# A change to a kernel

A Trainium2 kernel in raw Bass. Each change is traced through the code before it is run; then its result is given, and at the end why.

## The inputs

The reference program's inputs, by name, type and shape:

~~~text
x: float32 [4, 512, 512]
ctx_512: float32 [4, 512, 128]
L0_xattn_W0: float32 [8, 128, 64]
L0_xattn_a_self0: float32 [8, 64]
L0_xattn_a_neigh0: float32 [8, 64]
L0_xattn_b0: float32 [8, 64]
L0_xattn_W1: float32 [8, 512, 64]
L0_xattn_a_self1: float32 [8, 64]
L0_xattn_a_neigh1: float32 [8, 64]
L0_xattn_b1: float32 [8, 64]
L0_ffn_gate_w: float32 [64, 512]
L0_ffn_gate_up_proj: float32 [64, 512, 384]
L0_ffn_down_proj: float32 [64, 192, 512]
L0_ffn_shared_gate_w: float32 [384, 512]
L0_ffn_shared_up_w: float32 [384, 512]
L0_ffn_shared_down_w: float32 [512, 384]
~~~

## The kernel

This version passes the check below. Parts that the changes do not touch are left out, as marked.

~~~python
from contextlib import ExitStack
import concourse.bass as bass
import concourse.mybir as mybir
F32 = mybir.dt.float32
U32 = mybir.dt.uint32
I32 = mybir.dt.int32
F16 = mybir.dt.float16
ALU = mybir.AluOpType
ACT = mybir.ActivationFunctionType
AX_X = mybir.AxisListType.X
P = 128
B, N, D = 4, 512, 512
FIN, H, O = 128, 8, 64
T = B * N
NT = T // P
TB = N // P
KC = D // P
E, TOPK, CAP = 64, 6, 128
I = 192
IH = I // 2
REST = I - P
PAIRS = E // 2
HALF = D // 2
SI = 2 * I
SC = SI // P
ROW = D + E
EPS = 1e-5
LRELU = 0.2
MASK_VAL = -1e10
U = 6
UP2 = U // 2
GX = 8
YB = 8
LAST = 6
EARLY = 5
LATE = 8
EXP_FLOOR = -87.336
SLO = 8
SHI = CAP // SLO
AWAY = 64
EG = E // 8
ROUND = 12582912.0
FORCE_GENERAL = False
def due(value):
    return not (isinstance(value, int) and value <= 0)
def turns(engine, n):
    yield 0
    with engine.Fori(1, n) as i:
        yield i
class Kernel:
    pass
def allocate(nc, ctx, k):
    def sb(name, shape, dt=F32):
        return ctx.enter_context(nc.sbuf_tensor(name, shape, dt))
    k.x = sb("x", [P, NT, D])
    k.ident = sb("ident", [P, P])
    k.ones = sb("ones", [P, P])
    k.flag = sb("flag", [1, 1], I32)
    k.gateT = sb("gateT", [P, KC, E])
    k.upT = sb("upT", [P, KC, 2 * SI])
    k.downT = sb("downT", [P, SC, D])
# ... lines 62 to 73 left out
    k.psum = [ctx.enter_context(nc.psum_tensor(f"bank{i}", [P, 512], F32)) for i in range(8)]
def main_block(nc, k, a):
    with ExitStack() as ctx:
        def sb(name, shape, dt=F32):
            return ctx.enter_context(nc.sbuf_tensor(name, shape, dt))
        def sem(name):
            return ctx.enter_context(nc.semaphore(name))
        with ExitStack() as early:
            def er(name, shape, dt=F32):
                return early.enter_context(nc.sbuf_tensor(name, shape, dt))
# ... lines 84 to 87 left out
            absw1 = er("absw1", [P, H, KC, O], F16)
        xnT = sb("xnT", [P, KC, T])
        top = sb("top", [P, NT, 8])
        top_ix = sb("top_ix", [P, NT, 8], U32)
# ... lines 92 to 109 left out
        with ExitStack() as early:
            square = early.enter_context(nc.sbuf_tensor("square", [P, 2, D], F16))
        sg = sb("sg", [P, 2, N])
        shid0 = sb("shid0", [P, SC, N])
        with ExitStack() as first:
            def at(name, shape, dt=F32):
                return first.enter_context(nc.sbuf_tensor(name, shape, dt))
# ... lines 117 to 119 left out
            ctxT = at("ctxT", [P, 2, N])
            h1T = at("h1T", [P, 2, KC, N])
            ex1 = at("ex1", [P, 2, N])
            s2 = at("s2", [P, 2, H * O])
            ex2 = at("ex2", [P, 2, H * O])
            feat = at("feat", [P, TB, H * O])
            picked = at("picked", [P, TB, H * O])
            with ExitStack() as early:
                nodes = early.enter_context(nc.sbuf_tensor("nodes", [P, NT, FIN], F32))
            rest_hi = at("rest_hi", [P, EG, SHI, 8], F16)
            rest_lo = at("rest_lo", [P, SLO, E], F16)
            cross = at("cross", [P, EG, SLO, 8], F16)
            cross2 = at("cross2", [P, EG, SLO, 8], F16)
            wts = at("wts", [P, 2, TB, E])
            below = at("below", [P, TB, E])
            lgT = at("lgT", [E, N])
            ex = at("ex", [P, TB, E])
            topc = at("topc", [P, TB])
            esum = at("esum", [P, TB])
            rsum = at("rsum", [P, TB])
            key = at("key", [P, TB, E + 2])
            ktop = at("ktop", [P, TB, 8])
            krep = at("krep", [P, TB, E + 2])
            sel = at("sel", [P, NT, E], F16)
            seen = at("seen", [P, B, E], F16)
            part = at("part", [P, 2, E], F16)
            hi = at("hi", [P, TB, E], F16)
            lo = at("lo", [P, TB, E], F16)
            ones_hi = at("ones_hi", [P, TB, EG, SHI, 8], F16)
            ones_lo = at("ones_lo", [P, TB, SLO, E], F16)
            rest = at("rest", [P, E], F16)
# ... lines 151 to 204 left out
        LGS, RPOS, RFIN, LIST = (slice(0, 256), slice(256, 512)), slice(256, 320), slice(320, 384), slice(384, 448)
        POS, TBL, RTB, ST = bank[0], bank[7], bank[3], bank[5]
        RANKS = [(bank[0], bank[4])[b % 2][:, LGS[b % 2]] for b in range(B)]
        CS = (bank[0], bank[7])
        UP = bank[1:3]
        GT, GU, DN = bank[5:7], (bank[0], bank[7]), (bank[4], bank[3])
        wt = []
        for c in range(KC):
            wt.append(([gate_raw[:, :].rearrange("e (p c) -> e c p", c=KC)[:, c, :]], E, k.gateT[:, c, :]))
        for c in range(KC):
            for g in range(2):
                wt.append(([raw[:, g * SC + s, :].rearrange("q (p c) -> q c p", c=KC)[:, c, :] for s in range(SC)],
                           P, k.upT[:, c, g * SI:(g + 1) * SI]))
        for s in range(SC):
            wt.append(([raw_down[:, c, s * P:(s + 1) * P] for c in range(KC)], P, k.downT[:, s, :]))
        def wt_of(n):
            return range(2 * (n - 2), min(2 * (n - 2) + 2, len(wt))) if 2 <= n < 2 + (len(wt) + 1) // 2 else ()
        xn_of = {10: (0,), 11: (1, 2), 12: (3,), 15: (4, 5)}
        order = [("nodes", 0), ("nodes", 1)]
        for n in range(NT):
            if n % TB == TB - 1 and n // TB + 2 < B:
                order.append(("nodes", n // TB + 2))
            order += [("wt", j) for j in wt_of(n)]
            order += [("xn", m) for m in xn_of.get(n, ())]
            if n == 13:
                order.append(("lg", 0))
        order += [("xn", 6), ("xn", 7), ("lg", 1)]
        order += [("xn", m) for m in range(2 * TB, 3 * TB)] + [("lg", 2)]
        order += [("xn", m) for m in range(3 * TB, 4 * TB)] + [("lg", 3)]
        turn = {what: at_ for at_, what in enumerate(order)}
        units = 10
        def first_unit(e):
            return EARLY + min(e * (units * B - EARLY - LATE) // (E - 2), units * B - EARLY - LATE)
        sums = [a["out"], nc.dram_tensor("odd_sum", (T, D), F32, kind="Internal").ap()]
        def lane(e):
            return e % 2 if e < E - LAST else 0
        def earlier(e):
            return sum(lane(d) == lane(e) for d in range(e))
        in_lane = [sum(lane(e) == j for e in range(E)) for j in range(2)]
        gu_flat = gu_w[:].rearrange("p u c n -> p (u c n)")
        def part_of(j, b):
            if j == 0:
                return gu_flat[:, b * TB * D:(b + 1) * TB * D].rearrange("p (t d) -> p t d", t=TB)
            return xnT[:, :, b * N:(b + 1) * N] if b < B - 1 else y[:, 0:TB, :]
        node_after = {7: 2, 11: 3}
        ahead = [2, 3, 5, 7, 8, 9, 10, 11, 12, 12, 13, 14, 15, 15, 16] + [NT] * 3
        with nc.Block() as block:
            @block.sync
            def _(sp):
                def load_nodes(b):
                    sp.dma_start(nodes[:, b * TB:(b + 1) * TB, :],
                                 a["ctx"][b * N:(b + 1) * N, :].rearrange("(p t) f -> p t f", t=TB)).then_inc(nodes_in[b], 16)
                def load_x(b):
                    sp.dma_start(k.x[:, b * TB:(b + 1) * TB, :],
                                 a["x"][b].rearrange("(p t) d -> p t d", t=TB)).then_inc(x_in[b], 16)
                def store_node(b):
                    sp.wait_ge(node_ready, b + 1)
                    sp.dma_start(a[f"node_dram{b}"].rearrange("(p t) u -> p (t u)", t=TB),
                                 node[:, b * TB:(b + 1) * TB]).then_inc(node_stored[b], 16)
                def store_feat(n):
                    b, t = n // TB, n % TB
                    sp.wait_ge(z2_ready, n + 1)
                    sp.dma_start(a[f"feat_dram{b}"].rearrange("(p t) d -> p t d", t=TB)[:, t, :], feat[:, t, :]).then_inc(feat_out[t], 16)
                def clear(n):
                    if n == 0:
                        sp.wait_ge(zeroed, 1)
                    sp.dma_start(sums[n % 2][n // 2 * 2 * P:(n // 2 + 1) * 2 * P, :].rearrange("(p t) d -> p t d", t=2),
                                 shid0[:, 0:2, :]).then_inc(sums_clear, 16)
                def load_sum(j, b):
                    sp.dma_start(part_of(j, b), sums[j][b * N:(b + 1) * N, :].rearrange("(p t) d -> p t d", t=TB)).then_inc(sum_in[j][b], 16)
                def store_out(b):
                    sp.wait_ge(total_ready, (b + 1) * TB)
                    sp.dma_start(a["out"][b * N:(b + 1) * N, :].rearrange("(p t) d -> p t d", t=TB),
                                 k.x[:, b * TB:(b + 1) * TB, :]).then_inc(out_stored, 16)
                def load_up(e):
                    sp.dma_start(gu_w[:, e % U, :, :], a["gate_up"][e].rearrange("(p c) n -> p c n", c=KC)).then_inc(gu_in[e % U], 16)
                def load_down(q):
                    sp.dma_start(dn_w[:, q % UP2, :, :],
                                 a["down"][2 * q:2 * q + 2].rearrange("v i n -> (v i) n").rearrange("(c p) n -> p c n", p=P)
                                 ).then_inc(dn_in[q % UP2], 16)
# ... lines 285 to 317 left out
                for e in range(U, E):
                    sp.wait_ge(gu_done, e - U + 1)
                    load_up(e)
                    if e % 2 and e // 2 - 1 >= UP2:
                        sp.wait_ge(dn_done, 2 * (e // 2 - 1 - UP2) + 2)
                        load_down(e // 2 - 1)
# ... lines 324 to 340 left out
            def _(pool):
                counted = [0]
                def count(ins):
                    counted[0] += 1
                    ins.then_inc(pch, 1)
                    pool.wait_ge(pch, counted[0])
                count(nc.gpsimd.memset(k.ident[:], 0.0))
                nc.gpsimd.affine_select(out=k.ident[:], in_=k.ident[:], compare_op=ALU.not_equal, fill=1.0,
                                        base=0, pattern=[[-1, P]], channel_multiplier=1)
                nc.gpsimd.memset(k.ones[:], 1.0)
# ... lines 351 to 382 left out
                def node_of_node(b):
                    pool.wait_ge(node_stored[b], 16)
                    for t in range(b * TB, (b + 1) * TB):
                        pool.indirect_dma_start(
                            node2[:, t:t + 1], None, a[f"node_dram{b}"],
                            bass.IndirectOffsetOnAxis(ap=node[:, t:t + 1], axis=0)).then_inc(node2_in[b % 2], 16)
                def pick(b):
                    pool.wait_ge(node2_in[b % 2], 16 * TB * (b // 2 + 1))
                    for t in range(TB):
                        pool.wait_ge(feat_out[t], 16 * (b + 1))
                    if b:
                        pool.wait_ge(x2_ready, b * TB)
                    for t in range(TB):
                        pool.indirect_dma_start(
                            picked[:, t, :], None, a[f"feat_dram{b}"],
                            bass.IndirectOffsetOnAxis(ap=node2[:, b * TB + t:b * TB + t + 1], axis=0)).then_inc(picked_in[t], 16)
                def scale(b):
                    here = slice(b * TB, (b + 1) * TB)
                    pool.wait_ge(var_ready, b + 1)
                    if b >= 2:
                        pool.wait_ge(xn_ready, (b - 1) * TB)
                    count(nc.gpsimd.tensor_tensor(k.rstd[:, here], k.rstd[:, here], k.mhalf[:, here], ALU.pow))
                    nc.gpsimd.tensor_tensor(shift[:, b % 2, :], negmean[:], k.rstd[:, here], ALU.mult).then_inc(rstd_ready, 1)
                def count_seen(b):
                    pool.wait_ge(sel_ready, b + 1)
                    if b:
                        count(nc.gpsimd.tensor_tensor(part[:, 0, :], seen[:, b, :], sel[:, b * TB, :], ALU.add))
                        count(nc.gpsimd.tensor_tensor(part[:, 0, :], part[:, 0, :], sel[:, b * TB + 1, :], ALU.add))
                    else:
                        count(nc.gpsimd.tensor_tensor(part[:, 0, :], sel[:, 0, :], sel[:, 1, :], ALU.add))
                    count(nc.gpsimd.tensor_tensor(part[:, 1, :], sel[:, b * TB + 2, :], sel[:, b * TB + 3, :], ALU.add))
                    nc.gpsimd.tensor_tensor(seen[:, b + 1, :], part[:, 0, :], part[:, 1, :], ALU.add).then_inc(seen_ready, 1)
                    pool.wait_ge(seen_ready, b + 1)
# ... lines 416 to 447 left out
                def scatter(e):
                    pool.wait_ge(y_ready, e + 1)
                    if earlier(e):
                        pool.wait_ge(added[lane(e)], 16 * earlier(e))
                    pool.indirect_dma_start(sums[lane(e)], bass.IndirectOffsetOnAxis(ap=table[:, e:e + 1], axis=0),
                                            y[:, e % YB, :], None, compute_op=ALU.add).then_inc(added[lane(e)], 16)
                def gather(e):
                    if e >= GX:
                        pool.wait_ge(y_ready, e - GX + 1)
                    pool.indirect_dma_start(gx[:, e % GX, :], None, a["rows_dram"][:, :],
                                            bass.IndirectOffsetOnAxis(ap=table[:, e:e + 1], axis=0)).then_inc(g_in[e % GX], 16)
# ... lines 459 to 476 left out
            def _(pe):
                def begin_turn(what):
                    if turn[what] >= 2:
                        pe.wait_ge(turn_sb, turn[what] - 1)
                    return XT[turn[what] % 2]
                def nodes_turn(b):
                    pe.wait_ge(nodes_in[b], 16)
                    to = begin_turn(("nodes", b))
                    for t in range(TB):
                        last = nc.tensor.transpose(to[:, t * P:(t + 1) * P], nodes[:, b * TB + t, :], k.ident[:])
                    last.then_inc(turn_done, 1)
                def weight_turn(j):
                    parts, r, dst = wt[j]
                    if j == 0:
                        pe.wait_ge(raw_in, 64)
                    to = begin_turn(("wt", j))
                    for q, src in enumerate(parts):
                        last = nc.tensor.transpose(to[:, q * r:(q + 1) * r], src, k.ident[0:r, 0:r])
                    last.then_inc(turn_done, 1)
                def xn_turn(n):
                    pe.wait_ge(xn_ready, n + 1)
                    to = begin_turn(("xn", n))
                    for c in range(KC):
                        last = nc.tensor.transpose(to[:, c * P:(c + 1) * P], rows[:, (n // TB) % 2, n % TB, c * P:(c + 1) * P],
                                                   k.ident[:])
                    last.then_inc(turn_done, 1)
                def first_layer(b, c):
                    m = b * KC + c
                    if c == 0:
                        pe.wait_ge(turn_sb, turn[("nodes", b)] + 1)
                    if m >= 2:
                        pe.wait_ge(l1_exp, m - 1)
                    nc.tensor.matmul(L1[c % 2][:], w0[:].rearrange("f (p c) -> f c p", c=KC)[:, c, :], ctxT[:, b % 2, :],
                                     start=True, stop=True).then_inc(l1_done, 1)
                def second_layer(b, t):
                    n = b * TB + t
                    if n >= 2:
                        pe.wait_ge(s2_ready, n - 1)
                    if n == 0:
                        pe.wait_ge(w1_in, 16)
                    for c in range(KC):
                        if t == 0:
                            pe.wait_ge(h1_ready, b * KC + c + 1)
                        last = nc.tensor.matmul(L2[t % 2][:], h1T[:, b % 2, c, t * P:(t + 1) * P], w1[:, :, c, :],
                                                start=(c == 0), stop=(c == KC - 1))
                    last.then_inc(l2_done, 1)
                def gate(b):
                    pe.wait_ge(turn_sb, turn[("xn", b * TB + TB - 1)] + 1)
                    to = begin_turn(("lg", b))
                    for c in range(KC):
                        last = nc.tensor.matmul(to[0:E, :], k.gateT[:, c, :], xnT[:, c, b * N:(b + 1) * N],
                                                start=(c == 0), stop=(c == KC - 1))
                    last.then_inc(turn_done, 1)
                def turn_logits(b):
                    pe.wait_ge(turn_sb, turn[("lg", b)] + 1)
                    if b >= 2:
                        pe.wait_ge(lo_ready, b - 1)
                    elif b:
                        pe.wait_ge(s2_ready, NT)
                    else:
                        pe.wait_ge(colsum_read, 1)
                    for t in range(TB):
                        last = nc.tensor.transpose(RANKS[b][:, t * E:(t + 1) * E], lgT[:, t * P:(t + 1) * P], k.ident[0:E, 0:E])
                    last.then_inc(logits, 1)
                def place(b):
                    pe.wait_ge(sel_ready, b + 1)
                    if b:
                        pe.wait_ge(seen_ready, b)
                    else:
                        nc.tensor.matmul(POS[:, RPOS], k.tri[:], rest[:], start=True, stop=True)
                    mine = sel[:, b * TB:(b + 1) * TB, :]
                    last = nc.tensor.matmul(RANKS[b], k.tri[:], mine.rearrange("p t e -> p (t e)"), start=True, stop=False)
                    if b:
                        last = nc.tensor.matmul(RANKS[b], k.eighth[:],
                                                seen[:, b:b + 1, :].broadcast_to([P, TB, E]), start=False, stop=False)
                    for t in range(TB - 1):
                        nc.tensor.matmul(RANKS[b][:, (t + 1) * E:TB * E], k.upto[:],
                                         mine[:, t:t + 1, :].broadcast_to([P, TB - 1 - t, E]), start=False, stop=False)
                    for t in range(1, TB):
                        last = nc.tensor.matmul(RANKS[b][:, 0:t * E], k.strict[:],
                                                mine[:, t:t + 1, :].broadcast_to([P, t, E]), start=False, stop=(t == TB - 1))
                    last.then_inc(pos_done, 1)
                def invert(b):
                    pe.wait_ge(onehot_ready, b + 1)
                    if b == 0:
                        pe.wait_ge(colsum_read, 2)
                    for t in range(TB):
                        for g in range(EG):
                            last = nc.tensor.matmul(TBL[:, g * 64:(g + 1) * 64], ones_hi[:, t, g].rearrange("p a e -> p (a e)"),
                                                    ones_lo[:, t, :, g * 8:(g + 1) * 8],
                                                    start=(b == 0 and t == 0 and g == 0), stop=(b == B - 1 and t == TB - 1),
                                                    skip_group_check=True)
                    last.then_inc(tbl_done, 1)
                def invert_rest():
                    pe.wait_ge(resthot_ready, 1)
                    pe.wait_ge(s2_ready, NT)
                    for g in range(EG):
                        last = nc.tensor.matmul(RTB[:, g * 64:(g + 1) * 64], rest_hi[:, g].rearrange("p a e -> p (a e)"),
                                                rest_lo[:, :, g * 8:(g + 1) * 8], start=True, stop=True)
                    last.then_inc(resttbl_done, 1)
                def collect(to, of, picks, at_):
                    for lo_ in range(SLO):
                        last = nc.tensor.matmul(POS[:, to], picks[:, at_(lo_) * SHI:(at_(lo_) + SLO) * SHI],
                                                of[:, :, lo_, :], start=(lo_ == 0), stop=(lo_ == SLO - 1))
                    return last
                def half_up(b, s, g):
                    m = b * SC + s
                    if s == 0 and b:
                        pe.wait_ge(x3_ready, b * TB)
                    elif m:
                        pe.wait_ge(shid_ready if g else sg_ready, m)
                    else:
                        pe.wait_ge(l1_exp, NT)
                    for c in range(KC):
                        last = nc.tensor.matmul(UP[g][:], k.upT[:, c, g * SI + s * P:g * SI + (s + 1) * P],
                                                xnT[:, c, b * N:(b + 1) * N], start=(c == 0), stop=(c == KC - 1))
                    last.then_inc(sup_done, 1)
                def shared_down(b, t):
                    n = b * TB + t
                    if t >= 2:
                        pe.wait_ge(x3_ready, n - 1)
                    else:
                        pe.wait_ge(shid_ready, b * SC + SC)
                    for s in range(SC):
                        last = nc.tensor.matmul(UP[t % 2][:], shid[b % 2][:, s, t * P:(t + 1) * P], k.downT[:, s, :],
                                                start=(s == 0), stop=(s == SC - 1))
                    last.then_inc(sdn_done, 1)
                def unit(u):
                    b, r = u // units, u % units
                    if r < 2 * SC:
                        half_up(b, r // 2, r % 2)
                    else:
                        shared_down(b, r - 2 * SC)
                pe.wait_ge(consts, 1)
                nodes_turn(0)
                pe.wait_ge(w0_in, 16)
                for c in range(KC):
                    first_layer(0, c)
                nodes_turn(1)
                for n in range(NT):
                    b, t = n // TB, n % TB
                    if b + 1 < B:
                        first_layer(b + 1, t)
                    if t == TB - 1 and b + 2 < B:
                        nodes_turn(b + 2)
                    second_layer(b, t)
                    for j in wt_of(n):
                        weight_turn(j)
                    if n == 2 * TB - 1:
                        pe.wait_ge(absw_done, KC + 1)
                        pe.wait_ge(consts, 2)
                        nc.tensor.matmul(CS[0][0:1, :], k.eighth[:, 0:1], absw0[:], start=True, stop=True)
                        for c in range(KC):
                            last = nc.tensor.matmul(CS[1][0:1, :], k.eighth[:, 0:1], absw1[:, :, c, :], start=(c == 0), stop=(c == KC - 1))
                        last.then_inc(colsum_done, 1)
                    for m in xn_of.get(n, ()):
                        xn_turn(m)
                    if n == 13:
                        gate(0)
                    if n == 14:
                        turn_logits(0)
# ... lines 638 to 668 left out
                def statistics():
                    pe.wait_ge(stats_ready, 1)
                    for j in range(2):
                        nc.tensor.matmul(ST[0:1, j * P:(j + 1) * P], rowstat[:, j:j + 1], k.ident[:], start=True, stop=True)
                    for j in range(3):
                        last = nc.tensor.matmul(ST[0:1, 2 * P + j * H:2 * P + (j + 1) * H], bounds[:, j:j + 1], k.ident[0:H, 0:H],
                                                start=True, stop=True)
                    last.then_inc(stats_done, 1)
                def transposes(e):
                    pe.wait_ge(g_in[e % GX], 16 * (e // GX + 1))
                    if e >= 2:
                        pe.wait_ge(gxT_ready, e - 1)
                    for c in range(KC):
                        last = nc.tensor.transpose(GT[e % 2][:, c * P:(c + 1) * P], gx[:, e % GX, c * P:(c + 1) * P], k.ident[:])
                    last.then_inc(gT_done, 1)
                def hid_turn(e):
                    pe.wait_ge(hid_ready, e + 1)
                    for i, c in enumerate((1, 2) if e % 2 else (0,)):
                        last = nc.tensor.transpose(GU[e % 2][:, i * P:(i + 1) * P], hid[:, e // 2 % 2, c * P:(c + 1) * P], k.ident[:])
                    last.then_inc(hT_done, 1)
                def down_first(q):
                    pe.wait_ge(dn_in[q % UP2], 16 * (q // UP2 + 1))
                    pe.wait_ge(hidT_ready, 2 * q + 1)
                    if q:
                        pe.wait_ge(y_ready, 2 * q - 1)
                    nc.tensor.matmul(DN[0][:], hidT[:, q % 2, 0, :], dn_w[:, q % UP2, 0, :], start=True, stop=False)
# ... lines 695 to 709 left out
                for e in range(E):
# ... lines 711 to 724 left out
                    if e >= 2:
                        (down_rest if e % 2 else down_first)(e // 2 - 1)
                hid_turn(E - 1)
                down_first(PAIRS - 1)
# ... lines 729 to 733 left out
            def _(act):
                def evict(what, dst, src_of):
                    act.wait_ge(turn_done, turn[what] + 1)
                    nc.scalar.activation(dst, src_of(XT[turn[what] % 2]), ACT.Copy).then_inc(turn_sb, 1)
                def copy_nodes(b):
                    if b >= 2:
                        act.wait_ge(l1_done, (b - 1) * KC)
                    evict(("nodes", b), ctxT[:, b % 2, :], lambda src: src[:])
                def copy_weight(j):
                    parts, r, dst = wt[j]
                    evict(("wt", j), dst, lambda src: src[:, 0:r * len(parts)])
                def copy_xn(n):
                    if n == 0:
                        act.wait_ge(colsum_done, 1)
                    evict(("xn", n), xnT[:, :, n * P:(n + 1) * P], lambda src: src[:].rearrange("p (c q) -> p c q", c=KC))
                def copy_logits(b):
                    if b:
                        act.wait_ge(logits, b)
                    if b == 2:
                        act.wait_ge(squared, NT)
                    evict(("lg", b), lgT[:], lambda src: src[0:E, :])
                def first_layer(b, c):
                    m = b * KC + c
                    act.wait_ge(l1_done, m + 1)
                    if m >= 2:
                        act.wait_ge(h1_ready, m - 1)
                    if b >= 2 and c == 0:
                        act.wait_ge(l2_done, (b - 1) * TB)
                    nc.scalar.activation(ex1[:, c % 2, :], L1[c % 2][:], ACT.Exp, bias=b0t[:, c:c + 1])
                    nc.scalar.activation(h1T[:, b % 2, c, :], L1[c % 2][:], ACT.Relu,
                                         bias=b0t[:, c:c + 1]).then_inc(l1_exp, 1)
                def second_layer(b, t):
                    n = b * TB + t
                    act.wait_ge(s2_ready, n + 1)
                    if n >= 2:
                        act.wait_ge(z2_ready, n - 1)
                    nc.scalar.activation(ex2[:, t % 2, :], s2[:, t % 2, :], ACT.Exp)
                    if b:
                        act.wait_ge(feat_out[t], 16 * b)
                    nc.scalar.activation(feat[:, t, :], s2[:, t % 2, :], ACT.Relu).then_inc(l2_exp, 1)
                def squares(n):
                    act.wait_ge(x_in[n // TB], 16)
                    if n >= 2:
                        act.wait_ge(squared, n - 1)
                    nc.scalar.activation(square[:, n % 2, :], k.x[:, n, :], ACT.Square, accum_out=sumsq[:, n:n + 1]).then_inc(squared, 1)
                def norm(n):
                    b, t = n // TB, n % TB
                    if t == 0:
                        act.wait_ge(rstd_ready, b + 1)
                        if b >= 2:
                            act.wait_ge(rows_out[b % 2], 16)
                    nc.scalar.activation(rows[:, b % 2, t, :].rearrange("q (c p) -> q p c", c=KC),
                                         k.x[:, n, :].rearrange("q (p c) -> q p c", c=KC), ACT.Identity,
                                         scale=k.rstd[:, n:n + 1], bias=shift[:, b % 2, t:t + 1]).then_inc(xn_ready, 1)
                def store_rows(b):
                    act.wait_ge(xn_ready, (b + 1) * TB)
                    act.dma_start(a["rows_dram"][b * N:(b + 1) * N, 0:D].rearrange("(p t) r -> p t r", t=TB),
                                  rows[:, b % 2]).then_inc(rows_out[b % 2], 16)
                def gate_exp(b):
                    act.wait_ge(below_ready, b + 1)
                    if b:
                        act.wait_ge(wts_full, b)
                    for t in range(TB):
                        last = nc.scalar.activation(ex[:, t, :], below[:, t, :], ACT.Exp, accum_out=esum[:, t:t + 1])
                    last.then_inc(exp_done, 1)
                def silu(b, s):
                    m = b * SC + s
                    act.wait_ge(sup_done, 2 * m + 1)
                    if m >= 2:
                        act.wait_ge(shid_ready, m - 1)
                    nc.scalar.activation(sg[:, m % 2, :], UP[0][:], ACT.Silu).then_inc(sg_ready, 1)
                act.dma_start(b0t[:], a["b0"].rearrange("h o -> (h o)").rearrange("(p c) -> p c", c=KC)).then_inc(b0_in, 16)
                act.dma_start(b1bc[:], a["b1"].rearrange("h o -> (h o)").rearrange("(u d) -> u d", u=1)
                              .broadcast_to([P, H * O])).then_inc(b1_in, 16)
                copy_nodes(0)
                act.wait_ge(b0_in, 16)
                for c in range(KC):
                    first_layer(0, c)
                copy_nodes(1)
                for n in range(NT + 1):
                    b, t = n // TB, n % TB
                    if b + 1 < B:
                        first_layer(b + 1, t)
                    for j in wt_of(n - 1):
                        copy_weight(j)
                    for m in xn_of.get(n - 1, ()):
                        copy_xn(m)
                    if n - 1 == 13:
                        copy_logits(0)
                    if t == TB - 1 and b + 2 < B:
                        copy_nodes(b + 2)
                    if n:
                        second_layer((n - 1) // TB, (n - 1) % TB)
                    if n < NT:
                        squares(n)
                    if b == 0:
                        if t == 0:
                            nc.scalar.activation(absw0[:], w0[:], ACT.Abs).then_inc(absw_done, 1)
                            act.wait_ge(w1_in, 16)
                        nc.scalar.activation(absw1[:, 2 * t:2 * t + 2], w1[:, 2 * t:2 * t + 2], ACT.Abs).then_inc(absw_done, 1)
                    if n == 9:
                        norm(0)
                    if n == 10:
                        norm(1)
                        norm(2)
                    if n == 11:
                        norm(3)
                    if n == 12:
                        nc.scalar.activation(nodes[:], nodes[:], ACT.Abs).then_inc(abs_nodes, 1)
                    if n == 13:
                        store_rows(0)
# ... lines 845 to 876 left out
                def unit(u):
                    b, r = u // units, u % units
                    if r < 2 * SC and r % 2 == 0:
                        silu(b, r // 2)
                def gx_copy(e):
                    act.wait_ge(gT_done, e + 1)
                    if e >= 2:
                        act.wait_ge(gu_done, e - 1)
                    nc.scalar.activation(gxT[:, e % 2, :, :].rearrange("p c q -> p (c q)"), GT[e % 2][:],
                                         ACT.Copy).then_inc(gxT_ready, 1)
# ... lines 887 to 899 left out
            def _(dve):
                chain = [0]
                def link(ins):
                    chain[0] += 1
                    ins.then_inc(vch, 1)
                    dve.wait_ge(vch, chain[0])
                def first_layer(b, c):
                    m = b * KC + c
                    dve.wait_ge(l1_exp, m + 1)
                    nc.vector.scalar_tensor_tensor(h1T[:, b % 2, c, :], ex1[:, c % 2, :], -1.0,
                                                   h1T[:, b % 2, c, :], ALU.add, ALU.min).then_inc(h1_ready, 1)
                def elu2(n):
                    t = n % TB
                    dve.wait_ge(l2_exp, n + 1)
                    nc.vector.scalar_tensor_tensor(feat[:, t, :], ex2[:, t % 2, :], -1.0, feat[:, t, :],
                                                   ALU.add, ALU.min).then_inc(z2_ready, 1)
                def largest(n):
                    if n % TB == 0:
                        dve.wait_ge(x_in[n // TB], 16)
                    nc.vector.max(top[:, n, :], k.x[:, n, :]).then_inc(top_ready, 1)
                    dve.wait_ge(top_ready, n + 1)
                    nc.vector.max_index(top_ix[:, n, :], top[:, n, :], k.x[:, n, :]).then_inc(ix_ready, 1)
                    if n % TB == TB - 1:
                        b = n // TB
                        here = slice(b * TB, (b + 1) * TB)
                        dve.wait_ge(ix_ready, n + 1)
                        nc.vector.tensor_copy(node[:, here], top_ix[:, here, 0]).then_inc(node_ready, 1)
                def second_layer(n):
                    b, t = n // TB, n % TB
                    dve.wait_ge(l2_done, n + 1)
                    if n >= 2:
                        dve.wait_ge(l2_exp, n - 1)
                    else:
                        dve.wait_ge(b1_in, 16)
                    nc.vector.tensor_tensor(s2[:, t % 2, :], L2[t % 2][:], b1bc[:], ALU.add).then_inc(s2_ready, 1)
                def add(b, tiles):
                    for t in tiles:
                        n = b * TB + t
                        dve.wait_ge(picked_in[t], 16 * (b + 1))
                        dve.wait_ge(squared, n + 1)
                        nc.vector.tensor_tensor(k.x[:, n, :], k.x[:, n, :], picked[:, t, :], ALU.add).then_inc(x2_ready, 1)
                    for t in tiles:
                        dve.wait_ge(x2_ready, b * TB + t + 1)
                        last = nc.vector.bn_stats(bn[:, t, :], k.x[:, b * TB + t, :])
                    link(last)
                def scale_of(b):
                    here = slice(b * TB, (b + 1) * TB)
                    for t in range(TB):
                        last = nc.vector.bn_aggr(k.mv[:, b * TB + t, :], bn[:, t, :])
                    link(last)
                    if b:
                        dve.wait_ge(rstd_ready, b)
                    nc.vector.tensor_scalar(negmean[:], k.mv[:, here, 0], -1.0, None, ALU.mult)
                    nc.vector.tensor_scalar(k.rstd[:, here], k.mv[:, here, 1], EPS, None, ALU.add).then_inc(var_ready, 1)
                def sum_of_exp(b):
                    dve.wait_ge(exp_done, b + 1)
                    if b:
                        dve.wait_ge(wts_full, b)
                    nc.vector.reciprocal(rsum[:], esum[:]).then_inc(rsum_ready, 1)
                def choose(b):
                    lg = RANKS[b].rearrange("p (t e) -> p t e", t=TB)
                    mine = sel[:, b * TB:(b + 1) * TB, :]
                    dve.wait_ge(logits, b + 1)
                    link(nc.vector.tensor_reduce(topc[:], lg, AX_X, ALU.max))
                    if b:
                        sum_of_exp(b - 1)
                    nc.vector.tensor_tensor(below[:], lg, topc[:].rearrange("p (t u) -> p t u", u=1).broadcast_to([P, TB, E]),
                                            ALU.subtract).then_inc(below_ready, 1)
                    dve.wait_ge(below_ready, b + 1)
# ... lines 969 to 975 left out
                    if b == 0:
# ... lines 977 to 979 left out
                        nc.vector.tensor_scalar(resttok[:], rest[:], k.token[:, 0:1], None, ALU.mult)
                    else:
                        nc.vector.tensor_scalar(mine, krep[:, :, 0:E], -500.0, None, ALU.is_lt).then_inc(sel_ready, 1)
                        dve.wait_ge(sel_ready, b + 1)
                def split_high(b):
# ... lines 985 to 991 left out
                    nc.vector.scalar_tensor_tensor(lo[:].rearrange("p t e -> p (t e)"), hi[:].rearrange("p t e -> p (t e)"), -1.0,
                                                   RANKS[b], ALU.mult, ALU.add).then_inc(lo_ready, 1)
                    if b:
                        dve.wait_ge(tbl_done, b)
# ... lines 996 to 998 left out
                def split_low(b):
                    dve.wait_ge(lo_ready, b + 1)
                    if b:
                        dve.wait_ge(tbl_done, b)
                    for j in range(SLO):
                        last = nc.vector.tensor_scalar(ones_lo[:, :, j, :], lo[:], j / SLO + 1.0 / (2 * SLO) - 0.5, None, ALU.is_equal)
                    link(last)
                    for t in range(TB):
                        last = nc.vector.tensor_scalar(ones_lo[:, t, :, :].rearrange("p j e -> p (j e)"),
                                                       ones_lo[:, t, :, :].rearrange("p j e -> p (j e)"),
                                                       k.token[:, b * TB + t:b * TB + t + 1], None, ALU.mult)
                    last.then_inc(onehot_ready, 1)
                def split_rest():
                    for j in range(SLO):
                        nc.vector.scalar_tensor_tensor(rest_lo[:, j, :], rlo[:], j / SLO + 1.0 / (2 * SLO) - 0.5, resttok[:],
                                                       ALU.is_equal, ALU.mult)
                    nc.vector.tensor_tensor(rest_hi[:], rhi[:].rearrange("p (g u e) -> p g u e", u=1, e=8).broadcast_to([P, EG, SHI, 8]),
                                            k.digit[:].rearrange("p (v a u) -> p v a u", v=1, u=1).broadcast_to([P, EG, SHI, 8]),
                                            ALU.is_equal).then_inc(resthot_ready, 1)
                def cross_of(dst, src, ready):
                    nc.vector.tensor_tensor(dst[:].rearrange("p g l e -> p (g l) e"), src[:].rearrange("p (x e) -> p x e", e=8),
                                            k.same_e[:].rearrange("p (u e) -> p u e", u=1).broadcast_to([P, 64, 8]),
                                            ALU.mult).then_inc(ready, 1)
                def shared_up(b, s):
                    m = b * SC + s
                    dve.wait_ge(sup_done, 2 * m + 2)
                    dve.wait_ge(sg_ready, m + 1)
                    if s == 0 and b >= 2:
                        dve.wait_ge(sdn_done, (b - 1) * TB)
                    if m == 0:
                        dve.wait_ge(sums_clear, 16 * NT)
                    nc.vector.tensor_tensor(shid[b % 2][:, s, :], UP[1][:], sg[:, m % 2, :], ALU.mult).then_inc(shid_ready, 1)
                def shared_down(t):
                    dve.wait_ge(sdn_done, t + 1)
                    if t >= NT - TB:
                        dve.wait_ge(merged, t + 1)
                    nc.vector.tensor_tensor(k.x[:, t, :], UP[t % 2][:], k.x[:, t, :], ALU.add).then_inc(x3_ready, 1)
# ... lines 1036 to 1104 left out
                def statistics():
                    dve.wait_ge(sq_rstd, 1)
                    link(nc.vector.tensor_tensor(gap[:], gap[:], sumsq[:], ALU.mult))
                    link(nc.vector.tensor_scalar(gap[:], gap[:], -0.99, 23.7 * 6e-7, ALU.mult, ALU.add))
                    nc.vector.tensor_reduce(rowstat[:, 1:2], gap[:], AX_X, ALU.max).then_inc(stats_ready, 1)
# ... lines 1110 to 1126 left out
                def hidden(e):
                    v, q = e % 2, e // 2
                    dve.wait_ge(eg_ready, e + 1)
                    if v == 0 and q >= 2:
                        dve.wait_ge(hT_done, e - 2)
                    nc.vector.tensor_tensor(hid[:, q % 2, v * I:(v + 1) * I], GU[v][:, I:2 * I], eg[:], ALU.mult).then_inc(hid_ready, 1)
                def hidden_turned(e):
                    v, q = e % 2, e // 2
                    dve.wait_ge(hT_done, e + 1)
                    nc.vector.tensor_copy(hidT[:, q % 2, v:1 + 2 * v, :].rearrange("p c q -> p (c q)"),
                                          GU[v][:, 0:(1 + v) * P]).then_inc(hidT_ready, 1)
                def scaled(e):
                    dve.wait_ge(dn_done, e + 1)
                    if e >= YB:
                        dve.wait_ge(added[lane(e - YB)], 16 * (earlier(e - YB) + 1))
                    nc.vector.tensor_scalar(y[:, e % YB, :], DN[e % 2][:], gx[:, e % GX, D + e:D + e + 1], None,
                                            ALU.mult).then_inc(y_ready, 1)
                def unit(u):
                    b, r = u // units, u % units
                    if r >= 2 * SC:
                        shared_down(b * TB + r - 2 * SC)
                    elif r % 2:
                        shared_up(b, r // 2)
# ... lines 1150 to 1164 left out
                def merge(j, b):
                    dve.wait_ge(sum_in[j][b], 16)
                    for n in range(b * TB, (b + 1) * TB):
                        if j == 0 and b < B - 1:
                            dve.wait_ge(merged, n + 1)
                        elif j == 0 or b < B - 1:
                            dve.wait_ge(x3_ready, n + 1)
                        nc.vector.tensor_tensor(k.x[:, n, :], k.x[:, n, :], part_of(j, b)[:, n - b * TB, :],
                                                ALU.add).then_inc((total_ready, merged)[j], 1)
# ... lines 1174 to 1190 left out
def general_block(nc, k, a):
    with ExitStack() as ctx:
        def sb(name, shape, dt=F32):
            return ctx.enter_context(nc.sbuf_tensor(name, shape, dt))
        loaded = ctx.enter_context(nc.semaphore("g_loaded"))
        nodes_in = ctx.enter_context(nc.semaphore("g_nodes_in"))
        g_passed = ctx.enter_context(nc.semaphore("g_passed"))
# ... lines 1198 to 1218 left out
        def stage(vector=None, scalar=None, tensor=None, gpsimd=None, sync=None):
            with nc.Block() as block:
                if vector:
                    block.vector(lambda dve: vector())
                if scalar:
                    block.scalar(lambda act: scalar())
                if tensor:
                    block.tensor(lambda pe: tensor())
                if gpsimd:
                    block.gpsimd(lambda pool: gpsimd())
                if sync:
                    block.sync(sync)
        def flat(ap):
            return ap.rearrange("p t n -> p (t n)")
        def load_weights(sp):
            sp.dma_start(w0[:, 0, :].rearrange("f (h o) -> f h o", h=H), a["W0"].rearrange("h f o -> f h o")).then_inc(loaded, 16)
            for c in range(KC):
                sp.dma_start(w1[:, c, :].rearrange("f (h o) -> f h o", h=H),
                             a["W1"][:, c * P:(c + 1) * P, :].rearrange("h f o -> f h o")).then_inc(loaded, 16)
            for j, name in enumerate(("a_self0", "a_neigh0", "b0", "a_self1", "a_neigh1", "b1")):
                sp.dma_start(avec[:, j, :], a[name].rearrange("h o -> (h o)").rearrange("(u d) -> u d", u=1)
                             .broadcast_to([P, H * O])).then_inc(loaded, 16)
            sp.wait_ge(loaded, 16 * (1 + KC + 6))
# ... lines 1242 to 1244 left out
        def each(f, n=TB):
            def run():
                for t in range(n):
                    f(t)
            return run
        def layer(chunks, w, at):
            def products():
                for t in range(TB):
                    for c in range(chunks):
                        nc.tensor.matmul(bank[t][:], inT[:, c, t * P:(t + 1) * P], w[:, c, :],
                                         start=(c == 0), stop=(c == chunks - 1))
# ... lines 1256 to 1277 left out
                def attend():
                    for t in range(TB):
                        for c in range(TB):
                            nc.tensor.matmul(bank[t][:, 0:O], pT[:, t, c * P:(c + 1) * P], feat[:, c, bass.ds(h * O, O)],
                                             start=(c == 0), stop=(c == TB - 1))
# ... lines 1283 to 1290 left out
            def load(sp):
                sp.dma_start(xg[:], a["x"][bass.ds(b, 1)].rearrange("u (t p) d -> p (u t) d", p=P)).then_inc(nodes_in, 16)
                sp.dma_start(cg[:], a["ctx"][bass.ds(b * N, N), :].rearrange("(t p) f -> p t f", p=P)).then_inc(nodes_in, 16)
                sp.wait_ge(nodes_in, (b + 1) * 32)
                sp.sem_inc(g_passed, 1)
# ... lines 1296 to 1319 left out
def general_experts(nc, k, a):
    with ExitStack() as ctx:
        def sb(name, shape, dt=F32):
            return ctx.enter_context(nc.sbuf_tensor(name, shape, dt))
        w_in = ctx.enter_context(nc.semaphore("ge_w_in"))
        stored = ctx.enter_context(nc.semaphore("ge_stored"))
        g_passed = ctx.enter_context(nc.semaphore("ge_passed"))
        xnT = sb("ge_xnT", [P, KC, T])
# ... lines 1328 to 1350 left out
        def stage(vector=None, scalar=None, tensor=None, gpsimd=None, sync=None):
            with nc.Block() as block:
                if vector:
                    block.vector(lambda dve: vector())
                if scalar:
                    block.scalar(lambda act: scalar())
                if tensor:
                    block.tensor(lambda pe: tensor())
                if gpsimd:
                    block.gpsimd(lambda pool: gpsimd())
                if sync:
                    block.sync(sync)
        def products(to, pairs):
            for i, (left, right) in enumerate(pairs):
                nc.tensor.matmul(to, left, right, start=(i == 0), stop=(i == len(pairs) - 1))
        def begin():
            nc.vector.memset(key[:], 1.0)
            nc.vector.memset(seen[:], 0.0)
# ... lines 1369 to 1394 left out
        def take(n):
            stage(scalar=lambda: nc.scalar.activation(xt[:], xnT[:, :, bass.ds(n * P, P)], ACT.Copy))
        def add_to_x(n, src):
            here = k.x[:, bass.ds(n, 1), :].rearrange("q u d -> q (u d)")
            stage(vector=lambda: nc.vector.tensor_tensor(here, here, src, ALU.add))
        with nc.Fori(0, NT) as n:
            take(n)
            def ups():
                for j in range(2 * SC):
                    products(bank[j][:, 0:P], [(k.upT[:, c, j * P:(j + 1) * P], xt[:, c, :]) for c in range(KC)])
# ... lines 1405 to 1410 left out
            def load(sp):
                sp.dma_start(gu[:], a["gate_up"][bass.ds(e, 1)].rearrange("u (p c) n -> p (u c) n", c=KC)).then_inc(w_in, 16)
                sp.dma_start(dn[:], a["down"][bass.ds(e, 1)].rearrange("u (p j) n -> p (u j) n", j=2)).then_inc(w_in, 16)
                sp.wait_ge(w_in, (e + 1) * 32)
                sp.sem_inc(g_passed, 1)
# ... lines 1416 to 1429 left out
        def store(sp):
            for b in range(B):
                sp.dma_start(a["out"][b * N:(b + 1) * N, :].rearrange("(t p) d -> p t d", p=P),
                             k.x[:, b * TB:(b + 1) * TB, :]).then_inc(stored, 16)
            sp.wait_ge(stored, 16 * B)
        stage(sync=store)
def build(nc, a):
    k = Kernel()
    with ExitStack() as ctx:
        allocate(nc, ctx, k)
        main_block(nc, k, a)
        flag = nc.values_load(k.flag[0:1, 0:1], min_val=0, max_val=1)
        with nc.If(flag > 0):
            general_block(nc, k, a)
            general_experts(nc, k, a)
        nc.end_ifs()
_INS = {"x": "x", "ctx_512": "ctx", "L0_xattn_W0": "W0", "L0_xattn_a_self0": "a_self0",
# ... lines 1447 to 1450 left out
def kernel(**inputs):
# ... lines 1452 to 1456 left out
    for name, short in _INS.items():
# ... lines 1458 to 1461 left out
        a[short] = nc.dram_tensor(f"in_{short}", v.shape, mybir.dt.from_np(v.dtype), kind="ExternalInput").ap()
    a["out"] = nc.dram_tensor("out", (T, D), F32, kind="ExternalOutput").ap()
    for b in range(B):
        a[f"node_dram{b}"] = nc.dram_tensor(f"node_dram{b}", (N, 1), U32, kind="Internal").ap()
        a[f"feat_dram{b}"] = nc.dram_tensor(f"feat_dram{b}", (N, D), F32, kind="Internal").ap()
    a["rows_dram"] = nc.dram_tensor("rows_dram", (T, ROW), F32, kind="Internal").ap()
# ... lines 1468 to 1471 left out
~~~

## The check

Each version is built for the chip and then run in the instruction-level simulator with its race detector on. The run must end, and the outputs must be finite and agree with the reference within bounds. A version can fail by a data race, a semaphore race, a deadlock, NaN or inf, wrong values, a read of memory that it has not written, or a refusal by the build. The simulator fills memory that was never written with NaN and refuses most reads of bytes that still belong to an earlier tile.

## Change 1, to the kernel above

~~~diff
--- before.py
+++ after.py
@@ -132,7 +132,7 @@
             cross2 = at("cross2", [P, EG, SLO, 8], F16)
             wts = at("wts", [P, 2, TB, E])
             below = at("below", [P, TB, E])
-            lgT = at("lgT", [E, N])
+            lgT = at("lgT", [P, N // 2])
             ex = at("ex", [P, TB, E])
             topc = at("topc", [P, TB])
             esum = at("esum", [P, TB])
@@ -222,7 +222,7 @@
         xn_of = {10: (0,), 11: (1, 2), 12: (3,), 15: (4, 5)}
         order = [("nodes", 0), ("nodes", 1)]
         for n in range(NT):
-            if n % TB == TB - 1 and n // TB + 2 < B:
+            if n % TB == TB - 2 and n // TB + 2 < B:
                 order.append(("nodes", n // TB + 2))
             order += [("wt", j) for j in wt_of(n)]
             order += [("xn", m) for m in xn_of.get(n, ())]
@@ -524,8 +524,10 @@
                     pe.wait_ge(turn_sb, turn[("xn", b * TB + TB - 1)] + 1)
                     to = begin_turn(("lg", b))
                     for c in range(KC):
-                        last = nc.tensor.matmul(to[0:E, :], k.gateT[:, c, :], xnT[:, c, b * N:(b + 1) * N],
-                                                start=(c == 0), stop=(c == KC - 1))
+                        for h in range(2):
+                            last = nc.tensor.matmul(to[h * E:(h + 1) * E, 0:N // 2], k.gateT[:, c, :],
+                                                    xnT[:, c, b * N + h * N // 2:b * N + (h + 1) * N // 2],
+                                                    start=(c == 0), stop=(c == KC - 1))
                     last.then_inc(turn_done, 1)
                 def turn_logits(b):
                     pe.wait_ge(turn_sb, turn[("lg", b)] + 1)
@@ -535,8 +537,9 @@
                         pe.wait_ge(s2_ready, NT)
                     else:
                         pe.wait_ge(colsum_read, 1)
-                    for t in range(TB):
-                        last = nc.tensor.transpose(RANKS[b][:, t * E:(t + 1) * E], lgT[:, t * P:(t + 1) * P], k.ident[0:E, 0:E])
+                    for q in range(2):
+                        last = nc.tensor.transpose(RANKS[b].rearrange("p (h q e) -> p q h e", h=2, q=2)[:, q, :, :],
+                                                   lgT[:, q * P:(q + 1) * P], k.ident[:])
                     last.then_inc(logits, 1)
                 def place(b):
                     pe.wait_ge(sel_ready, b + 1)
@@ -615,11 +618,13 @@
                 nodes_turn(1)
                 for n in range(NT):
                     b, t = n // TB, n % TB
-                    if b + 1 < B:
+                    if b + 1 < B and n:
                         first_layer(b + 1, t)
-                    if t == TB - 1 and b + 2 < B:
+                    second_layer(b, t)
+                    if n == 0:
+                        first_layer(b + 1, t)
+                    if t == TB - 2 and b + 2 < B:
                         nodes_turn(b + 2)
-                    second_layer(b, t)
                     for j in wt_of(n):
                         weight_turn(j)
                     if n == 2 * TB - 1:
@@ -751,7 +756,7 @@
                         act.wait_ge(logits, b)
                     if b == 2:
                         act.wait_ge(squared, NT)
-                    evict(("lg", b), lgT[:], lambda src: src[0:E, :])
+                    evict(("lg", b), lgT[:], lambda src: src[:, 0:N // 2])
                 def first_layer(b, c):
                     m = b * KC + c
                     act.wait_ge(l1_done, m + 1)
@@ -814,14 +819,14 @@
                     b, t = n // TB, n % TB
                     if b + 1 < B:
                         first_layer(b + 1, t)
+                    if t == TB - 1 and b + 2 < B:
+                        copy_nodes(b + 2)
                     for j in wt_of(n - 1):
                         copy_weight(j)
                     for m in xn_of.get(n - 1, ()):
                         copy_xn(m)
                     if n - 1 == 13:
                         copy_logits(0)
-                    if t == TB - 1 and b + 2 < B:
-                        copy_nodes(b + 2)
                     if n:
                         second_layer((n - 1) // TB, (n - 1) % TB)
                     if n < NT:
~~~

### Trace

1. The hunks in order.
   - `lgT` goes from `[E, N]` to `[P, N // 2]`, F32 (2048 to 1024 bytes a partition).
   - `order` places `("nodes", b+2)` at `n % TB == TB - 2`, so it renumbers `turn`, which drives `XT` parity and the `turn_done`/`turn_sb` values.
   - `gate` writes two 64-partition halves, 256 columns each.
   - `turn_logits` does two 128x128 transposes into a strided view of `RANKS[b]`.
   - PE main loop: at n = 0 `second_layer` precedes `first_layer`; `nodes_turn(b+2)` moves to t = TB-2, after `second_layer`.
   - `copy_logits` evicts `src[:, 0:N // 2]`.
   - ACT main loop: `copy_nodes(b+2)` stays at t = TB-1 but moves before the weight and xn copies.

2. Is the folded logits layout consistent? Half h takes tokens `b*N + h*256` onward and lands on partitions 64h to 64h+63, columns 0 to 255. Transpose q reads columns 128q to 128q+127 of all 128 rows, giving output column h*64+e. The token tile is t = 2h+q. The destination `"p (h q e) -> p q h e"` puts that at column 128h+64q+e = 64t+e, the old place. The eviction writes all 128 x 256 elements that the transposes read. The mapping is right.

3. Can the interleaved groups in `gate` destroy each other? Both h groups are open at once in one bank, and each starts with `start=(c == 0)`. h = 0 writes partitions 0 to 63 (quadrants 0 and 1), h = 1 writes 64 to 127 (quadrants 2 and 3). The Trainium skill's PSUM page says that a first matmul clears the written bits of its bank only over the quadrants it writes, and that groups in different quadrants are independent. Output start 64 is a legal column position, and the contraction still uses all 128 partitions. Each half sums c = 0 to 3. This closes.

4. Is the stepped transpose output harmful? It is fp32, and the pairing effect on that page concerns 1- and 2-byte elements. The identity is now 128x128, matching 128 input partitions. `RANKS[b]` is 256 columns of one bank, and the two q outputs are disjoint. No fault follows here.

5. Does the n = 0 swap on PE block? `second_layer(0, 0)` waits `w1_in` 16 and `h1_ready` 1 to 4. Those come from DVE's `first_layer` after `l1_exp` 1 to 4, and ACT reaches these in its prologue, fed by PE's four prologue matmuls. ACT at n = 0 then waits `l1_done` 5, which PE supplies after `second_layer(0, 0)`. That matmul group needs nothing from ACT's n = 0 body. The printed lines show no cycle; the SP lines that load w1 are left out.

6. Do PE and ACT agree on the turn order? `wt_of(2)` is `range(0, 2)`. The list begins nodes0 = 0, nodes1 = 1, then at n = 2 nodes2 = 2, wt0 = 3, wt1 = 4, then wt2 = 5, wt3 = 6. PE at n = 2 issues `nodes_turn(2)`, wt0, wt1. ACT at n = 3 does `copy_nodes(2)`, then `wt_of(2)`, so wt0 and wt1. The sequences agree, and parity 0, 1, 0 gives the expected banks.

7. Is `ctxT` safe under the earlier node turn? `copy_nodes(2)` waits `l1_done` (2-1)*4 = 4, meaning that the four matmuls reading `ctxT[:, 0]` are done. `copy_nodes(3)` waits 8, covering the readers of slot 1. No overwrite occurs early.

8. PE now issues three turns in its n = 2 body, while `XT` has two banks. Can the third start? `begin_turn` waits `turn_sb >= turn[what] - 1`.
   - nodes2, turn 2: waits for 1. ACT's prologue `copy_nodes(0)` meets it.
   - wt0, turn 3: waits for 2. `copy_nodes(1)` meets it.
   - wt1, turn 4: waits for 3. This needs the eviction of turn 2, nodes2.

9. Where does ACT evict nodes2? In the n = 3 body, and that body starts with `first_layer(b + 1, t)` = `first_layer(1, 3)`. There m = 1*4+3 = 7, and the first line is `act.wait_ge(l1_done, m + 1)`, so 8. Only then comes `copy_nodes(2)`, whose `evict` raises `turn_sb` to 3.

10. How many `l1_done` increments exist while PE stands at wt1? The prologue gives 4, n = 0 gives `first_layer(1, 0)`, n = 1 gives `first_layer(1, 1)`, n = 2 gives `first_layer(1, 2)`: total 7. The eighth is PE's `first_layer(1, 3)` in the n = 3 body, behind `weight_turn(1)` in program order. So PE waits for `turn_sb` 3, ACT waits for `l1_done` 8, and each is the only source of the other's missing increment. ACT's other evictions before that point are only nodes0 and nodes1, since `wt_of(n - 1)` is empty for n up to 2. The cycle is closed.

11. Why did the old order avoid this? There n = 2 held wt0 = 2 and wt1 = 3; the latter waited for 2, already met. nodes2 = 4 was issued at n = 3, after PE's `first_layer(1, 3)`, so ACT could pass its wait of 8 and evict the weights and the nodes. Two pending turns fit two banks; three do not.

12. Does the same happen at the later node turn? nodes3 = 11, wt8 = 12, wt9 = 13 at n = 6. wt9 waits `turn_sb` 12, which needs nodes3 evicted at ACT's n = 7, behind `l1_done` 12 from PE's n = 7. The same cycle would form, but the first is met earlier.

13. Weighing: the logits fold holds in layout and in written bits, and the n = 0 swap shows no cycle. The PE/ACT cycle in steps 8 to 10 depends on counts alone and not on timing, so every schedule meets it, ahead of any gate or logits work. Forecast: the run stops with PE at `turn_sb >= 3` and ACT at `l1_done >= 8`.

Verdict before the run: it deadlocks (chance of passing: 2 in 100).

### Result

The version deadlocked.

~~~text
DeadlockException: Deadlock detected!
simulate(): machine quiescent with 35 timeline(s) still parked — deadlock:
  core 0 I-1209: parked on SemWait { wait: SyncWait { sync_type: semaphore, id: 135, ant_name: Some("turn_sb"), wait_mode: sem_ge_imm, wait_value: Some(3), wait_reg: None }, receive_overhead_ns: 29 }
  core 0 I-3306: parked on SemWait { wait: SyncWait { sync_type: semaphore, id: 136, ant_name: Some("l1_done"), wait_mode: sem_ge_imm, wait_value: Some(8), wait_reg: None }, receive_overhead_ns: 4 }
  core 0 I-390: parked on SemWait { wait: SyncWait { sync_type: semaphore, id: 123, ant_name: Some("node_stored1"), wait_mode: sem_ge_imm, wait_value: Some(16), wait_reg: None }, receive_overhead_ns: 8 }
  core 0 I-4063: parked on SemWait { wait: SyncWait { sync_type: semaphore, id: 137, ant_name: Some("l1_exp"), wait_mode: sem_ge_imm, wait_value: Some(8), wait_reg: None }, receive_overhead_ns: 7 }
[cut]
~~~

## Trying a fix

Steps 8 to 10 found this fault: I-1209 is PE's `turn_sb` wait for 3, and I-3306 is ACT's `l1_done` wait for 8. The repair evicts nodes2 before ACT's `first_layer(1, 3)`; the same swap covers step 12's nodes3. The message is cut.

~~~diff
--- before.py
+++ after.py
@@ -818,8 +818,8 @@
                 for n in range(NT + 1):
                     b, t = n // TB, n % TB
+                    if t == TB - 1 and b + 2 < B:
+                        copy_nodes(b + 2)
                     if b + 1 < B:
                         first_layer(b + 1, t)
-                    if t == TB - 1 and b + 2 < B:
-                        copy_nodes(b + 2)
                     for j in wt_of(n - 1):
                         copy_weight(j)
~~~

At n = 3 `copy_nodes(2)` needs `l1_done` 4 and `turn_done` 3, both supplied before PE stands at wt1; at n = 7 it needs 8 and 12, supplied likewise. `ctxT` readers stay covered and the turn order is unchanged. What remains is what the deadlock hid: the folded logits have not run, and the smaller `lgT` shifts later tensors against left-out ones that may share their bytes. A pass is more likely than not. Chance of passing: 77 in 100.

The patched version passed the check.

The run confirms that nodes2 and nodes3, evicted ahead of ACT's `first_layer`, let PE pass, and that the folded logits agree in the simulator; the patched version was not run on a chip. The patch cures the fault and adds no wait. It gives up only ACT's freedom to start that layer before the eviction. Issuing PE's `first_layer(b + 1, TB - 1)` ahead of the weight turns would also serve, untried.

## Why change 1 failed

The deciding rule comes from the code: each wait's only missing increment lies behind the other engine's wait. Before the change, PE's `first_layer(1, 3)` stood ahead of the nodes turn, so ACT's route to the eviction was open. Each engine runs its own instruction stream and synchronizes through semaphores, so a chip would hang too.

The trace in hindsight. The forecast was right, by the right cause. Steps 8 to 10 decided it. Step 12's second cycle recounts: nodes3 = 11, wt8 = 12, wt9 = 13, with wt9 waiting for `turn_sb` 12 and ACT for `l1_done` 12. The patched version keeps these turn numbers and puts the eviction ahead of ACT's wait. Its pass supports the folded `gate` and `turn_logits` (steps 2 to 4) and the n = 0 swap (step 5), which it keeps; in the simulator, not on the chip. Step 5 left the unprinted loading of `w1` open.

To carry over. When a turn in a two-bank ping-pong moves earlier on the producing engine, recount each `begin_turn` wait and check that the consumer's eviction it needs does not stand behind a wait for something the producer issues later.
